# A change to a kernel

A Trainium2 kernel in Tile. Each change is traced through the code before it is run; then its result is given, and at the end why.

## The inputs

From the reference program:

~~~python
kernel_name = 'mk_adj_resnorm_d2_adj_512_c99611'
def setup_inputs(seed: int = 0):
    np.random.seed(seed)
    _w = jnp.asarray
    def _rec_inputs():
        import jax
        import jax.numpy as jnp
        _gk = jax.random.key(seed)
        x = -0.0002928 + 1 * jax.random.normal(jax.random.fold_in(_gk, 1), (128, 128, 512), jnp.float32)
        _a = jax.random.bernoulli(jax.random.fold_in(_gk, 2), 0.125, (128, 128, 128))
        adj = _a
        return x, adj
    x, adj = _rec_inputs()
    def _L0_gnn_setup():
        import jax, jax.numpy as jnp
        import numpy as np
        QUERY_DIM = 512
        HEADS = 4
        DIM_HEAD = 64
        INNER = HEADS * DIM_HEAD
        B, N = (4, 2048)
        key = jax.random.key(seed)
        ks = jax.random.split(key, 6)
        s = 1.0 / np.sqrt(QUERY_DIM)
        x = jax.random.normal(ks[0], (B, N, QUERY_DIM), dtype=jnp.float32)
        adjacency_mask = jax.random.randint(ks[1], (B, N, N), 0, 2) > 0
        Wq = jax.random.normal(ks[2], (QUERY_DIM, INNER), dtype=jnp.float32) * s
        Wk = jax.random.normal(ks[3], (QUERY_DIM, INNER), dtype=jnp.float32) * s
        Wv = jax.random.normal(ks[4], (QUERY_DIM, INNER), dtype=jnp.float32) * s
        Wo = jax.random.normal(ks[5], (INNER, QUERY_DIM), dtype=jnp.float32) * (1.0 / np.sqrt(INNER))
        bo = jnp.zeros((QUERY_DIM,), dtype=jnp.float32)
        return {'x': x, 'adjacency_mask': adjacency_mask, 'Wq': Wq, 'Wk': Wk, 'Wv': Wv, 'Wo': Wo, 'bo': bo}
    _L0_gnn_all = _L0_gnn_setup()
    _L0_gnn_in = {k: v for k, v in _L0_gnn_all.items() if k in ('Wq', 'Wk', 'Wv', 'Wo', 'bo', )}
    del _L0_gnn_all
    def _L1_gnn_setup():
        import jax, jax.numpy as jnp
        import numpy as np
        EMB = 512
        HEADS = 8
        HEAD_DIM = 64
        INNER = HEADS * HEAD_DIM
        B, S = (2, 2048)
        SCALE = HEAD_DIM ** (-0.5)
        MIN_SCORE = -1000000000.0
        LN_EPS = 1e-05
        key = jax.random.key(seed)
        ks = jax.random.split(key, 6)
        x = jax.random.normal(ks[0], (B, S, EMB), dtype=jnp.float32)
        graph_mask = jax.random.uniform(ks[1], (B, S, S)) < 0.05
        gamma = jnp.ones((EMB,), jnp.float32)
        beta = jnp.zeros((EMB,), jnp.float32)
        w_qkv = jax.random.normal(ks[2], (3 * INNER, EMB), jnp.float32) * EMB ** (-0.5)
        w_out = jax.random.normal(ks[3], (EMB, INNER), jnp.float32) * INNER ** (-0.5)
        b_out = jnp.zeros((EMB,), jnp.float32)
        return {'x': x, 'graph_mask': graph_mask, 'gamma': gamma, 'beta': beta, 'w_qkv': w_qkv, 'w_out': w_out, 'b_out': b_out}
    _L1_gnn_all = _L1_gnn_setup()
    _L1_gnn_in = {k: v for k, v in _L1_gnn_all.items() if k in ('gamma', 'beta', 'w_qkv', 'w_out', 'b_out', )}
    del _L1_gnn_all
    return {
        "x": x,
        "adj": adj,
        "L0_gnn_Wq": _L0_gnn_in["Wq"],
        "L0_gnn_Wk": _L0_gnn_in["Wk"],
        "L0_gnn_Wv": _L0_gnn_in["Wv"],
        "L0_gnn_Wo": _L0_gnn_in["Wo"],
        "L0_gnn_bo": _L0_gnn_in["bo"],
        "L1_gnn_gamma": _L1_gnn_in["gamma"],
        "L1_gnn_beta": _L1_gnn_in["beta"],
        "L1_gnn_w_qkv": _L1_gnn_in["w_qkv"],
        "L1_gnn_w_out": _L1_gnn_in["w_out"],
        "L1_gnn_b_out": _L1_gnn_in["b_out"],
    }
~~~

## The kernel

This version passes the check below.

~~~python
from contextlib import ExitStack
import numpy as np
import concourse.bass as bass
import concourse.tile as tile
from concourse import mybir
from concourse._compat import with_exitstack
from concourse.masks import make_identity
F32 = mybir.dt.float32
U8 = mybir.dt.uint8
AF = mybir.ActivationFunctionType
ALU = mybir.AluOpType
AX = mybir.AxisListType
PSUM = bass.MemoryType.PSUM
P = 128
D = 64
G = 2
EPS = 1e-5
NEG0 = -float(np.finfo(np.float32).max)
NEG1 = -1e9
SCALE = D ** -0.5
@with_exitstack
def kernel_body(ctx: ExitStack, tc: tile.TileContext, x, adj, wq, wk, wv, wo, bo,
                            gamma, beta, w_qkv, w_out, b_out, out):
    nc = tc.nc
    B, N, E = x.shape
    KC = E // P
    NG = B // G
    T = G * N
    INNER = (wq.shape[1], w_out.shape[1])
    HEADS = (INNER[0] // D, INNER[1] // D)
    const = ctx.enter_context(tc.tile_pool(name="const", bufs=1))
    one = ctx.enter_context(tc.tile_pool(name="one", bufs=1))
    two = ctx.enter_context(tc.tile_pool(name="two", bufs=2))
    three = ctx.enter_context(tc.tile_pool(name="three", bufs=3))
    six = ctx.enter_context(tc.tile_pool(name="six", bufs=6))
    dram = ctx.enter_context(tc.tile_pool(name="dram", bufs=2, space=bass.MemoryType.DRAM))
    ps_mm = ctx.enter_context(tc.tile_pool(name="ps_mm", bufs=4, space=PSUM))
    ps_st = ctx.enter_context(tc.tile_pool(name="ps_st", bufs=1, space=PSUM))
    ctx.enter_context(tc.manual_schedule())
    def mm_tile(name):
        return ps_mm.tile([P, 512], F32, tag="mm", name=name)
    later, latest = [], []
    def flush(what=later):
        while what:
            what.pop(0)()
    R, M = {}, {}
    spare = []
    def spare_rows(pool, tag, n):
        rows_n = pool.tile([P, n, E], F32, tag=tag, name=f"raw_{tag}_{len(spare)}")
        spare.extend(rows_n[:, i] for i in range(n))
    for i in range(4):
        spare_rows(six, "r", 2)
    for tag, n in (("qk1", 4), ("v1", 2), ("xT1", 2)):
        spare_rows(one, tag, n)
    def load(g):
        if g >= NG:
            return
        R[g] = six.tile([P, G, E], F32, tag="r", name=f"r_{g}")
        M[g] = six.tile([P, G, N], U8, tag="m", name=f"m_{g}")
        nc.sync.dma_start(R[g], x[g * G:(g + 1) * G].rearrange("b n e -> n b e"))
        nc.sync.dma_start(M[g], adj[g * G:(g + 1) * G].rearrange("b i j -> i b j"))
    load(0)
    ident = const.tile([P, P], F32, name="ident")
    make_identity(nc, ident)
    eye = const.tile([P, P], U8, name="eye")
    nc.vector.tensor_copy(eye, ident)
    mhalf = const.tile([P, 4], F32, name="mhalf")
    nc.gpsimd.memset(mhalf, -0.5)
    HF = INNER[0] // 2
    w0 = const.tile([P, KC, 2, 3, HF], F32, name="w0")
    ws0 = const.tile([P, 3, KC // 2, 3, HF], F32, name="ws0")
    for h in range(2):
        for i, w in enumerate((wq, wk, wv)):
            nc.sync.dma_start(w0[:, :, h, i, :], w[:, h * HF:(h + 1) * HF].rearrange("(c p) f -> p c f", p=P))
    load(1)
    wo0 = const.tile([P, INNER[0] // P, E], F32, name="wo0")
    nc.sync.dma_start(wo0, wo.rearrange("(c p) f -> p c f", p=P))
    bias0 = const.tile([P, E], F32, name="bias0")
    nc.sync.dma_start(bias0, bo[None, :].to_broadcast([P, E]))
    bias1 = const.tile([P, E], F32, name="bias1")
    nc.sync.dma_start(bias1, b_out[None, :].to_broadcast([P, E]))
    w1 = const.tile([P, KC, 3 * INNER[1]], F32, name="w1")
    wo1 = const.tile([P, INNER[1] // P, E], F32, name="wo1")
    gb_raw = const.tile([2 * KC, P], F32, name="gb_raw")
    gb = const.tile([P, 2 * KC], F32, name="gb")
    setup = []
    def load_transposed(dst, src, name, scaled=0):
        rows, cols = src.shape
        raws = []
        for r in range(rows // P):
            raw = spare.pop(0)
            nc.sync.dma_start(raw, src[r * P:(r + 1) * P, :])
            raws.append(raw)
        def part(r):
            raw = raws[r]
            pt = mm_tile(f"{name}t_{r}")
            for c in range(cols // P):
                nc.tensor.transpose(pt[:, c * P:(c + 1) * P], raw[:, c * P:(c + 1) * P], ident)
            to = dst[:, :, r * P:(r + 1) * P]
            pt = pt.rearrange("p (c f) -> p c f", f=P)
            if r * P < scaled:
                nc.scalar.activation(to, pt, AF.Copy, scale=SCALE)
            elif r % 2:
                nc.scalar.copy(to, pt)
            else:
                nc.vector.tensor_copy(to, pt)
        setup.extend(lambda r=r: part(r) for r in range(rows // P))
    nc.sync.dma_start(gb_raw[:KC], gamma.rearrange("(c p) -> c p", p=P))
    nc.sync.dma_start(gb_raw[KC:], beta.rearrange("(c p) -> c p", p=P))
    def turn_gamma_beta():
        pt = mm_tile("gb_t")
        nc.tensor.transpose(pt[:, :2 * KC], gb_raw, ident[:2 * KC, :2 * KC])
        nc.vector.tensor_copy(gb, pt[:, :2 * KC])
    I1 = INNER[1]
    KH = KC // 2
    w1qk = w1[:, :, :2 * I1].rearrange("p c (t h f) -> p c t h f", t=2, h=2)
    w1v = w1[:, :, 2 * I1:].rearrange("p c (h f) -> p c h f", h=2)
    wsqk = const.tile([P, 3, KH, 2, I1 // 2], F32, name="wsqk")
    wsv = const.tile([P, 3, KH, I1 // 2], F32, name="wsv")
    def weight_sums(w, ws):
        for c in range(KH):
            if w is w1qk:
                b11, b12 = w[:, c, :, 0], w[:, c, :, 1]
                b21, b22 = w[:, KH + c, :, 0], w[:, KH + c, :, 1]
            else:
                b11, b12 = w[:, c, 0], w[:, c, 1]
                b21, b22 = w[:, KH + c, 0], w[:, KH + c, 1]
            combine(b11, b12, b21, b22, ws[:, 0, c], ws[:, 1, c], ws[:, 2, c])
    def combine(b11, b12, b21, b22, t2, t3, t4):
        nc.vector.tensor_sub(t3, b22, b12)
        nc.vector.tensor_sub(b12, b12, b11)
        nc.vector.tensor_sub(t2, b22, b12)
        nc.vector.tensor_sub(t4, b21, t2)
    def weight_sums_0():
        combine(*(w0[:, c:c + KH, h].rearrange("p c t f -> p c (t f)") for c in (0, KH) for h in range(2)),
                *(ws0[:, i].rearrange("p c t f -> p c (t f)") for i in range(3)))
    WSO = tuple(const.tile([P, 3, i // P // 2, E // 2], F32, name=f"wso{l}") for l, i in enumerate(INNER))
    def weight_sums_out(l):
        hk = INNER[l] // P // 2
        w = (wo0, wo1)[l]
        combine(*(w[:, c:c + hk, h * E // 2:(h + 1) * E // 2] for c in (0, hk) for h in range(2)),
                *(WSO[l][:, i] for i in range(3)))
    load_transposed(w1, w_qkv, "w_qkv", scaled=INNER[1])
    setup.append(turn_gamma_beta)
    load_transposed(wo1, w_out, "w_out")
    WO = (wo0, wo1)
    RATIO, XT, QK, V, QKV = {}, {}, {}, {}, {}
    def put(t, name):
        scr = dram.tile(list(t.shape), F32, tag=name.split("_")[0], name=name)
        nc.sync.dma_start(scr, t)
        return scr
    def fetch(dst, scr):
        src = scr.rearrange("(a r) q x -> r q a x", r=32)
        for q in range(4):
            nc.sync.dma_start(dst[32 * q:32 * q + 32], src[:, q])
    SCR, RAW = {}, {}
    def turn(l, g):
        if not 0 <= g < NG:
            return
        t = one.tile([P, 4, G * KC * 32], F32, tag="turned_in", name=f"turned{l}_{g}")
        for b in range(G):
            nc.vector.transpose(t.rearrange("p a (b c i) -> p a b c i", b=G, c=KC)[:, :, b],
                                R[g][:, b].rearrange("p (c a i) -> p a c i", a=4, i=32))
        SCR[l] = put(t, f"scr{l}_{g}")
    def arrive(l, g):
        if not 0 <= g < NG:
            return
        RAW[l] = one.tile([P, 4, G, KC, 32], F32, tag="raw", name=f"raw{l}_{g}")
        fetch(RAW[l].rearrange("p a b c i -> p a (b c i)"), SCR[l])
    def transposed(g):
        xT = XT[0, g] = one.tile([P, KC, T], F32, tag="xT0", name=f"xT0_{g}")
        for b in range(G):
            pt = mm_tile(f"xt{g}_{b}")
            for c in range(KC):
                nc.tensor.transpose(pt[:, c * N:(c + 1) * N], R[g][:, b, c * P:(c + 1) * P], ident)
            (nc.scalar.copy, nc.vector.tensor_copy)[b](xT[:, :, b * N:(b + 1) * N],
                                                       pt.rearrange("p (c n) -> p c n", c=KC))
        sums(0, g)
    def in_order(g):
        if not 0 <= g < NG:
            return
        xT = XT[0, g] = one.tile([P, KC, T], F32, tag="xT0", name=f"xT0_{g}")
        for b in range(G):
            nc.scalar.copy(xT[:, :, b * N:(b + 1) * N].rearrange("p c (a j) -> p a c j", a=4),
                           RAW[0][:, :, b])
        sums(0, g)
    def finish(g, half):
        if not 0 <= g < NG:
            return
        raw = RAW[1]
        if half == 0:
            XT[1, g] = one.tile([P, KC, T], F32, tag="xT1", name=f"xT1_{g}")
        xT = XT[1, g]
        for c in range(half * KH, (half + 1) * KH):
            nc.scalar.activation(xT[:, c, :].rearrange("p (b a j) -> p b a j", b=G, a=4),
                                 raw[:, :, :, c, :].rearrange("p a b j -> p b a j"),
                                 AF.Identity, bias=gb[:, KC + c:KC + c + 1], scale=gb[:, c:c + 1])
        if half == 1:
            sums(1, g)
    def sums(l, g):
        xs = XS[l, g] = one.tile([P, 4, KH, N], F32, tag=f"xs{l}", name=f"xs{l}_{g}")
        halves_sums(xs, XT[l, g].rearrange("p (h c) (b n) -> p b h c n", h=2, b=2))
    def halves_sums(xs, a):
        s1, s2, s3, s4 = (xs[:, i] for i in range(4))
        for o, a0, a1, op in ((s1, a[:, 1, 0], a[:, 1, 1], ALU.add),
                              (s2, s1, a[:, 0, 0], ALU.subtract),
                              (s4, a[:, 0, 1], s2, ALU.subtract),
                              (s3, a[:, 0, 0], a[:, 1, 0], ALU.subtract)):
            nc.gpsimd.tensor_tensor(o, a0, a1, op=op)
    XS, ACC, EV = {}, {}, {}
    INTO = {1: ("a", True), 2: ("c", True), 6: ("a", False), 5: ("f", True), 7: ("a", False),
            4: ("a", False), 3: ("f", False)}
    def product(kind, g, i):
        if not 0 <= g < NG:
            return
        xT = XT[1, g].rearrange("p (h c) (b n) -> p b h c n", h=2, b=2)
        xs = XS[1, g]
        left = {1: xT[:, 0, 0], 2: xT[:, 0, 1], 3: xs[:, 3], 4: xT[:, 1, 1], 5: xs[:, 0],
                6: xs[:, 1], 7: xs[:, 2]}[i]
        w, ws = (w1qk, wsqk) if kind == "qk" else (w1v, wsv)
        def right(c):
            return {1: lambda: w[:, c, :, 0] if kind == "qk" else w[:, c, 0],
                    2: lambda: w[:, KH + c, :, 0] if kind == "qk" else w[:, KH + c, 0],
                    3: lambda: w[:, KH + c, :, 1] if kind == "qk" else w[:, KH + c, 1],
                    4: lambda: ws[:, 2, c], 5: lambda: w[:, c, :, 1] if kind == "qk" else w[:, c, 1],
                    6: lambda: ws[:, 0, c], 7: lambda: ws[:, 1, c]}[i]()
        which, first = INTO[i]
        if first and which == "c":
            ACC[kind, which] = mm_tile(f"{kind}{which}_{g}")
        elif first:
            ACC[kind, which] = ps_st.tile([P, 512], F32, tag=which, name=f"{kind}{which}_{g}")
        acc = ACC[kind, which]
        if kind == "qk":
            todo = [(acc[:, (t * 2 + j) * P:(t * 2 + j + 1) * P], right(c)[:, t, j * P:(j + 1) * P],
                     left[:, c], c) for t in range(2) for j in range(2) for c in range(KH)]
        else:
            todo = [(acc[:, :I1 // 2], left[:, c], right(c), c) for c in range(KH)]
        for n, (o, lhsT, rhs, c) in enumerate(todo):
            nc.tensor.matmul(o, lhsT, rhs, start=first and n == 0, stop=n == len(todo) - 1,
                             skip_group_check=True)
        taken(kind, g, i, acc)
    def taken(kind, g, i, acc):
        if i == 1:
            if kind == "qk":
                QK[1, g] = one.tile([P, 2 * I1 // P, T], F32, tag="qk1", name=f"qk1_{g}")
            else:
                V[1, g] = one.tile([P, G, I1], F32, tag="v1", name=f"v1_{g}")
        n = 512 if kind == "qk" else I1 // 2
        src = acc[:, :n]
        def whole(b, h):
            if kind == "qk":
                return QK[1, g].rearrange("p (t h j) n -> p t h j n", t=2, h=2)[:, :, h, :, b * N:(b + 1) * N]
            return V[1, g][:, b, h * n:(h + 1) * n]
        def like(ap, b, h):
            return ap.rearrange("p (t j n) -> p t j n", t=2, j=2) if kind == "qk" else ap
        if i in (1, 5, 6):
            e = one.tile([P, 512], F32, tag=f"e{i}", name=f"e{kind}{i}_{g}")[:, :n]
            EV[kind, i] = e
            nc.scalar.copy(e, src)
        elif i == 4:
            nc.scalar.copy(whole(1, 0), like(src, 1, 0))
        elif i in (2, 3, 7):
            b, h, e = {2: (0, 0, 1), 3: (0, 1, 6), 7: (1, 1, 5)}[i]
            nc.vector.tensor_add(whole(b, h), like(src, b, h), like(EV[kind, e], b, h))
    def product_0(g, *which):
        if not 0 <= g < NG:
            return
        xT = XT[0, g].rearrange("p (h c) (b n) -> p b h c n", h=2, b=2)
        xs = XS[0, g]
        for i in which:
            left = {1: xT[:, 0, 0], 2: xT[:, 0, 1], 3: xs[:, 3], 4: xT[:, 1, 1], 5: xs[:, 0],
                    6: xs[:, 1], 7: xs[:, 2]}[i]
            right = {1: w0[:, :KH, 0], 2: w0[:, KH:, 0], 3: w0[:, KH:, 1], 4: ws0[:, 2],
                     5: w0[:, :KH, 1], 6: ws0[:, 0], 7: ws0[:, 1]}[i]
            bank, first = INTO[i]
            if i == 1:
                QKV[g] = two.tile([P, G, 2, 3, P], F32, tag="qkv0", name=f"qkv0_{g}")
            if first and bank == "c":
                ACC[0, bank] = mm_tile(f"c0_{g}")
            elif first:
                ACC[0, bank] = ps_st.tile([P, 512], F32, tag=f"{bank}0", name=f"{bank}0_{g}")
            acc = ACC[0, bank]
            todo = [(t, c) for t in range(3) for c in range(KH)]
            for n, (t, c) in enumerate(todo):
                lhsT, rhs = (right[:, c, t], left[:, c]) if t < 2 else (left[:, c], right[:, c, t])
                nc.tensor.matmul(acc[:, t * P:(t + 1) * P], lhsT, rhs, start=first and n == 0,
                                 stop=n == len(todo) - 1, skip_group_check=True)
            src = acc[:, :3 * P]
            def whole(b, h):
                return QKV[g][:, b, h].rearrange("p t n -> p (t n)")
            if i in (1, 5, 6):
                EV[0, i] = one.tile([P, 3 * P], F32, tag=f"e0_{i}", name=f"e0_{i}_{g}")
                nc.scalar.copy(EV[0, i], src)
            elif i == 4:
                nc.scalar.copy(whole(1, 0), src)
            else:
                b, h, e = {2: (0, 0, 1), 3: (0, 1, 6), 7: (1, 1, 5)}[i]
                nc.vector.tensor_add(whole(b, h), src, EV[0, e])
    def out_product(l, g, *which):
        if not 0 <= g < NG:
            return
        aT, so = AT[l, g], SO[l, g]
        hk = INNER[l] // P // 2
        w, ws = WO[l], WSO[l]
        EH = E // 2
        for i in which:
            left = {1: aT[:, 0, :hk], 2: aT[:, 0, hk:], 3: so[:, 3], 4: aT[:, 1, hk:], 5: so[:, 0],
                    6: so[:, 1], 7: so[:, 2]}[i]
            right = {1: w[:, :hk, :EH], 2: w[:, hk:, :EH], 3: w[:, hk:, EH:], 4: ws[:, 2],
                     5: w[:, :hk, EH:], 6: ws[:, 0], 7: ws[:, 1]}[i]
            bank, first = INTO[i]
            if first and bank == "c":
                ACC["o", bank] = mm_tile(f"oc{l}_{g}")
            elif first:
                ACC["o", bank] = ps_st.tile([P, 512], F32, tag=(bank, f"{bank}0")[l], name=f"o{bank}{l}_{g}")
            acc = ACC["o", bank][:, :EH]
            for c in range(hk):
                nc.tensor.matmul(acc, left[:, c], right[:, c], start=first and c == 0, stop=c == hk - 1,
                                 skip_group_check=True)
            b, h = {1: (0, 0), 2: (0, 0), 6: (0, 1), 3: (0, 1), 5: (1, 1), 7: (1, 1), 4: (1, 0)}[i]
            part = R[g][:, b, h * EH:(h + 1) * EH]
            nc.vector.tensor_add(part, acc, part)
    SM, SUM, NMAX, PT, AT, SO = {}, {}, {}, {}, {}, {}
    def members(k):
        s, b = divmod(k, G)
        return [(l, g, b) for l, g in ((0, s - 1), (1, s - 3)) if 0 <= g < NG]
    def scores(k):
        both = members(k)
        made = []
        for l, g, b in both:
            H_ = HEADS[l]
            ps = [mm_tile(f"sc{l}_{g}_{b}_{s}").rearrange("p (k n) -> p k n", n=N) for s in range(2)]
            t = slice(b * N, (b + 1) * N)
            for h in range(H_):
                r = slice((h % 2) * D, (h % 2 + 1) * D)
                if l == 0:
                    q_, k_ = (QKV[g][r, b, h // 2, i, :] for i in range(2))
                else:
                    q_, k_ = (QK[1, g][r, i * H_ // 2 + h // 2, t] for i in range(2))
                nc.tensor.matmul(ps[h % 2][:, h // 2, :], q_, k_, start=True, stop=True)
            made.append((l, g, b, ps))
        return made
    def with_self(g):
        if 0 <= g < NG:
            nc.vector.tensor_tensor(M[g], M[g], eye[:, None, :].to_broadcast([P, G, N]), op=ALU.max)
    def masked(made, layer):
        for l, g, b, ps in made:
            if l != layer:
                continue
            K = HEADS[l] // 2
            mask = M[g][:, b, :]
            sm = two.tile([P, 2, K, N], F32, tag=f"sm{l}", bufs=1, name=f"sm{l}_{g}_{b}")
            nc.gpsimd.memset(sm, (NEG0, NEG1)[l])
            for s in range(2):
                nc.vector.copy_predicated(sm[:, s], mask[:, None, :].to_broadcast([P, K, N]),
                                          ps[s][:, :K, :])
            nmax = three.tile([P, 2, K], F32, tag=f"nmax{l}", name=f"nmax{l}_{g}_{b}")
            nc.vector.tensor_reduce(nmax, sm, AX.X, ALU.max, negate=True)
            total = three.tile([P, 2, K], F32, tag=f"total{l}", name=f"total{l}_{g}_{b}")
            SM[l, g, b], SUM[l, g, b], NMAX[l, g, b] = sm, total, nmax
    def exps(l, k):
        b = k % G
        g = k // G - (1, 3)[l]
        if not 0 <= g < NG:
            return
        K = HEADS[l] // 2
        sm, nmax, total = SM[l, g, b], NMAX.pop((l, g, b)), SUM[l, g, b]
        for s in range(2):
            for k in range(K):
                nc.scalar.activation(sm[:, s, k, :], sm[:, s, k, :], AF.Exp, bias=nmax[:, s, k:k + 1],
                                     accum_out=total[:, s, k:k + 1])
    def normalised(k):
        for l, g, b in members(k):
            K = HEADS[l] // 2
            sm = SM[l, g, b]
            rec = three.tile([P, 2, K], F32, tag=f"rec{l}", name=f"rec{l}_{g}_{b}")
            nc.vector.reciprocal(rec, SUM.pop((l, g, b)))
            nc.gpsimd.tensor_tensor(sm, sm, rec[:, :, :, None].to_broadcast([P, 2, K, N]),
                                    op=ALU.mult)
    def blocks(k, *layers):
        both = members(k)
        if not both:
            return
        slots = {0: (0, HEADS[0]), 1: (HEADS[0], HEADS[0] + HEADS[1])}
        if 0 in layers:
            SCR["t"] = (one.tile([P, 4, sum(HEADS), 32], F32, tag="turned", name=f"turned_{k}"),
                        one.tile([P, 4, sum(HEADS), 32], F32, tag="pT", bufs=2, name=f"pT_{k}"))
        t, pT = SCR["t"]
        for l, g, b in both:
            if l in layers:
                lo, hi = slots[l]
                sm = SM.pop((l, g, b)).rearrange("p s k (q r) -> p q (s k) r", r=32)
                nc.vector.transpose(t[:, :, lo:hi, :], sm)
                PT[l, g, b] = pT[:, :, lo:hi, :]
        if 1 in layers:
            lo, hi = slots[both[0][0]][0], slots[both[-1][0]][1]
            t, pT = (u[:, :, lo:hi, :].rearrange("p a h i -> p a (h i)") for u in (t, pT))
            SCR["p"] = pT, put(t, f"scrp{hi - lo}_{k}")
    def blocks_direct(k):
        for l, g, b in members(k):
            K = HEADS[l] // 2
            sm = SM.pop((l, g, b))
            pT = one.tile([P, 4, sum(HEADS), 32], F32, tag="pT", bufs=2, name=f"pT_{k}")
            PT[l, g, b] = pT[:, :, :2 * K, :]
            for s in range(2):
                pt = mm_tile(f"pt_{k}_{s}")
                for kk in range(K):
                    nc.tensor.transpose(pt[:, kk * N:(kk + 1) * N], sm[:, s, kk, :], ident)
                (nc.scalar.copy, nc.vector.tensor_copy)[s](
                    pT[:, :, s * K:(s + 1) * K, :].rearrange("p a h r -> p h a r"),
                    pt.rearrange("p (h a r) -> p h a r", h=K, a=4))
    def probs_arrive(k):
        if members(k):
            fetch(*SCR["p"])
    def attend(s):
        for l, g in ((0, s - 2), (1, s - 4)):
            if not 0 <= g < NG:
                continue
            K = HEADS[l] // 2
            aT = AT[l, g] = one.tile([P, G, K, N], F32, tag=f"aT{l}", name=f"aT{l}_{g}")
            for b in range(G):
                pT = PT.pop((l, g, b))
                if l == 1 or b == 0:
                    pm = mm_tile(f"av{l}_{g}_{b}").rearrange("p (k n) -> p k n", n=N)
                for h in range(HEADS[l]):
                    i, kk = h % 2, h // 2
                    o = pm[i * D:(i + 1) * D, (b * K if l == 0 else 0) + kk, :]
                    v = (QKV[g][:, b, kk, 2, i * D:(i + 1) * D] if l == 0
                         else V[1, g][:, b, h * D:(h + 1) * D])
                    nc.tensor.matmul(o.rearrange("p (a r) -> p a r", r=32), v, pT[:, :, i * K + kk, :],
                                     start=True, stop=True)
                if l == 1:
                    nc.scalar.copy(aT[:, b], pm)
                elif b == G - 1:
                    nc.scalar.copy(aT.rearrange("p b k n -> p (b k) n"), pm)
    def out_sums(l, g):
        if not 0 <= g < NG:
            return
        K = HEADS[l] // 2
        so = SO[l, g] = one.tile([P, 4, K // 2, N], F32, tag=("so", "xs0")[l], name=f"so{l}_{g}")
        halves_sums(so, AT[l, g].rearrange("p b (h c) n -> p b h c n", h=2))
    def addend(l, g):
        if not 0 <= g < NG:
            return
        if l == 1:
            for b in range(G):
                nc.scalar.activation(R[g][:, b], R[g][:, b], AF.Copy, scale=RATIO[g][:, b:b + 1])
        nc.gpsimd.tensor_tensor(R[g], R[g], (bias0, bias1)[l][:, None, :].to_broadcast([P, G, E]),
                                op=ALU.add)
    MV = {}
    def stats(l, g, b):
        if not 0 <= g < NG:
            return
        if b == 0:
            MV[l, g] = two.tile([P, G, nc.vector.BN_AGGR_DIM], F32, tag="mv", name=f"mv{l}_{g}")
        st = three.tile([P, nc.vector.BN_STATS_DIM], F32, tag="st", name="st")
        nc.vector.bn_stats(st, R[g][:, b])
        nc.vector.bn_aggr(MV[l, g][:, b], st)
        if b == G - 1:
            roots(l, g)
    def power(l, g, var, n, plus, times=1.0):
        ve = two.tile([P, G], F32, tag=f"ve{n}", name=f"ve{l}{n}_{g}")
        nc.gpsimd.tensor_scalar(ve, var, times, plus, op0=ALU.mult, op1=ALU.add)
        root = two.tile([P, G], F32, tag=f"root{n}", name=f"root{l}{n}_{g}")
        nc.gpsimd.tensor_tensor(root, ve, mhalf[:, :G], op=ALU.pow)
        return ve, root
    def roots(l, g):
        mv = MV[l, g]
        if l == 0:
            ve1, root = power(l, g, mv[:, :, 1], 1, EPS * EPS, 1.0 + EPS)
        else:
            ve1, root = power(l, g, mv[:, :, 1], 1, EPS)
        shift = two.tile([P, G], F32, tag="shift", name=f"shift{l}_{g}")
        nc.gpsimd.tensor_tensor(shift, mv[:, :, 0], root, op=ALU.mult)
        nc.gpsimd.tensor_scalar_mul(shift, shift, -1.0)
        def ratios():
            ratio = RATIO[g] = three.tile([P, G], F32, tag="ratio", bufs=5, name=f"ratio_{g}")
            _, root0 = power(l, g, mv[:, :, 1], 0, EPS)
            nc.gpsimd.tensor_tensor(ratio, ve1, root, op=ALU.mult)
            nc.gpsimd.tensor_tensor(ratio, ratio, root0, op=ALU.mult)
        def norms():
            for b in range(G):
                nc.scalar.activation(R[g][:, b], R[g][:, b], AF.Identity, bias=shift[:, b:b + 1],
                                     scale=root[:, b:b + 1])
            if l == 1:
                nc.sync.dma_start(out[g * G:(g + 1) * G].rearrange("b n e -> n b e"), R[g])
        later.append(norms)
        if l == 0:
            latest.append(ratios)
    def p(kind, g, *which):
        for i in which:
            product(kind, g, i)
    def opening():
        transposed(0)
        nc.scalar.activation(w0[:, :, :, 0, :], w0[:, :, :, 0, :], AF.Copy, scale=SCALE)
        product_0(0, 1, 2)
        weight_sums_0()
        product_0(0, 5, 6, 3)
        made = scores(2)
        masked(made, 0)
        exps(0, 2)
        product_0(0, 7, 4)
        for _ in range(4):
            setup.pop(0)()
        load(2)
        normalised(2)
        transposed(1)
        blocks(2, 0, 1)
        probs_arrive(2)
        made = scores(3)
        masked(made, 0)
        exps(0, 3)
        product_0(1, 1, 5)
        for _ in range(4):
            setup.pop(0)()
        normalised(3)
        blocks(3, 0, 1)
        probs_arrive(3)
        turn(0, 2)
        weight_sums_out(0)
        product_0(1, 2, 6, 3)
        while setup:
            setup.pop(0)()
        product_0(1, 7, 4)
        arrive(0, 2)
        weight_sums(w1qk, wsqk)
        weight_sums(w1v, wsv)
        weight_sums_out(1)
        in_order(2)
    def step(s):
        k = 2 * s
        load(s + 1)
        made = scores(k)
        masked(made, 0)
        masked(made, 1)
        exps(0, k)
        addend(0, s - 2)
        if s == NG + 3:
            addend(1, s - 4)
        with_self(s - 2)
        p("qk", s - 3, 4)
        product_0(s, 1)
        attend(s)
        exps(1, k)
        out_sums(0, s - 2)
        product_0(s, 5, 2)
        out_product(0, s - 2, 1, 5, 2)
        if s < NG:
            normalised(k)
            addend(1, s - 4)
        out_product(0, s - 2, 6)
        product_0(s, 6)
        if s < NG:
            blocks(k, 0)
        out_product(0, s - 2, 3, 7)
        stats(0, s - 2, 0)
        product_0(s, 3)
        out_product(0, s - 2, 4)
        stats(0, s - 2, 1)
        product_0(s, 7)
        p("v", s - 3, 1, 5)
        if s >= NG:
            normalised(k)
            if s < NG + 3:
                addend(1, s - 4)
            blocks(k, 0)
        blocks(k, 1)
        p("v", s - 3, 2)
        flush()
        turn(1, s - 2)
        arrive(1, s - 2)
        probs_arrive(k)
        k += 1
        made = scores(k)
        masked(made, 0)
        p("v", s - 3, 6)
        product_0(s, 4)
        exps(0, k)
        masked(made, 1)
        exps(1, k)
        p("v", s - 3, 3)
        out_sums(1, s - 4)
        flush(latest)
        out_product(1, s - 4, 1, 5, 2)
        p("v", s - 3, 7)
        out_product(1, s - 4, 6, 3)
        finish(s - 2, 0)
        p("v", s - 3, 4)
        normalised(k)
        turn(0, s + 1)
        finish(s - 2, 1)
        out_product(1, s - 4, 7)
        stats(1, s - 4, 0)
        if s < NG + 2:
            blocks(k, 0, 1)
        else:
            blocks_direct(k)
        arrive(0, s + 1)
        if s < NG + 2:
            probs_arrive(k)
        p("qk", s - 2, 1)
        out_product(1, s - 4, 4)
        stats(1, s - 4, 1)
        p("qk", s - 2, 2, 5, 6)
        in_order(s + 1)
        flush()
        p("qk", s - 2, 3, 7)
    opening()
    for s in range(2, NG + 4):
        step(s)
_INS = ['x', 'adj', 'L0_gnn_Wq', 'L0_gnn_Wk', 'L0_gnn_Wv', 'L0_gnn_Wo', 'L0_gnn_bo', 'L1_gnn_gamma',
        'L1_gnn_beta', 'L1_gnn_w_qkv', 'L1_gnn_w_out', 'L1_gnn_b_out']
_OUTS = [((128, 128, 512), 'float32')]
def kernel(**inputs):
    import numpy as _np
    import concourse.bacc as _bacc
    import concourse.tile as _tile
    from concourse import mybir as _mybir
    from concourse.bass_utils import run_bass_kernel_spmd as _run
    nc = _bacc.Bacc("TRN2", target_bir_lowering=False, num_devices=1)
    arrays, args = {}, []
    for name in _INS:
        a = _np.ascontiguousarray(inputs[name])
        arrays[f"in_{name}_dram"] = a
        args.append(nc.dram_tensor(f"in_{name}_dram", a.shape, _mybir.dt.from_np(a.dtype), kind="ExternalInput").ap())
    for i, (shape, dtype) in enumerate(_OUTS):
        dt = _mybir.dt.from_np(_np.dtype(dtype))
        args.append(nc.dram_tensor(f"out_{i}_dram", shape, dt, kind="ExternalOutput").ap())
    with _tile.TileContext(nc) as tc:
        kernel_body(tc, *args)
    r = _run(nc, [arrays], core_ids=[0])
    got = tuple(r.results[0][f"out_{i}_dram"] for i in range(len(_OUTS)))
    return got[0]
~~~

## The check

Each version is built for the chip and then run in the instruction-level simulator with its race detector on. The run must end, and the outputs must be finite and agree with the reference within bounds. A version can fail by a data race, a semaphore race, a deadlock, NaN or inf, wrong values, a read of memory that it has not written, or a refusal by the build. The simulator fills memory that was never written with NaN and refuses most reads of bytes that still belong to an earlier tile. Tile gives a tile its slot at its first write; tiles of one tag take their slots in the order in which the code first writes them, while other ready work may be reordered; a deadlock over slots is found when the kernel is built. The race detector takes semaphore waits and drains, with what follows from them, as order. Queue order serves between TensorE's matmuls and transposes, except in the row-tile case below; on another engine it does not order a compute instruction's write after an earlier compute instruction's read, whatever the distance. It also counts as data races, when nothing orders them, two engines on one PSUM bank and 32-partition quadrant, reads included; two matmuls from different row tiles of one tiling mode into one bank and quadrant; and two Pool instructions in which different Q7 cores both read or both write the same 16 partitions, the cores being counted from each operand's start partition. A wait on an engine's compute instruction covers its earlier compute instructions. Most reads of SBUF or PSUM bytes last written under another tensor's name are refused, padding included.

## Change 1, to the kernel above

~~~diff
--- before.py
+++ after.py
@@ -127,9 +127,9 @@
                 b21, b22 = w[:, KH + c, 0], w[:, KH + c, 1]
             combine(b11, b12, b21, b22, ws[:, 0, c], ws[:, 1, c], ws[:, 2, c])
     def combine(b11, b12, b21, b22, t2, t3, t4):
-        nc.vector.tensor_sub(t3, b22, b12)
         nc.vector.tensor_sub(b12, b12, b11)
         nc.vector.tensor_sub(t2, b22, b12)
+        nc.vector.tensor_sub(t3, t2, b11)
         nc.vector.tensor_sub(t4, b21, t2)
     def weight_sums_0():
         combine(*(w0[:, c:c + KH, h].rearrange("p c t f -> p c (t f)") for c in (0, KH) for h in range(2)),
@@ -197,6 +197,20 @@
                                  AF.Identity, bias=gb[:, KC + c:KC + c + 1], scale=gb[:, c:c + 1])
         if half == 1:
             sums(1, g)
+    def finish_direct(g):
+        xT = XT[1, g] = one.tile([P, KC, T], F32, tag="xT1", name=f"xT1_{g}")
+        for b in range(G):
+            pt = mm_tile(f"ht{g}_{b}")
+            for c in range(KC):
+                nc.tensor.transpose(pt[:, c * N:(c + 1) * N], R[g][:, b, c * P:(c + 1) * P], ident)
+            for c in range(KC):
+                o, i = xT[:, c, b * N:(b + 1) * N], pt[:, c * N:(c + 1) * N]
+                scale, bias = gb[:, c:c + 1], gb[:, KC + c:KC + c + 1]
+                if b == 0:
+                    nc.scalar.activation(o, i, AF.Identity, bias=bias, scale=scale)
+                else:
+                    nc.vector.tensor_scalar(o, i, scale, bias, op0=ALU.mult, op1=ALU.add)
+        sums(1, g)
     def sums(l, g):
         xs = XS[l, g] = one.tile([P, 4, KH, N], F32, tag=f"xs{l}", name=f"xs{l}_{g}")
         halves_sums(xs, XT[l, g].rearrange("p (h c) (b n) -> p b h c n", h=2, b=2))
@@ -312,7 +326,8 @@
             if first and bank == "c":
                 ACC["o", bank] = mm_tile(f"oc{l}_{g}")
             elif first:
-                ACC["o", bank] = ps_st.tile([P, 512], F32, tag=(bank, f"{bank}0")[l], name=f"o{bank}{l}_{g}")
+                ACC["o", bank] = ps_st.tile([P, 512], F32, tag=(bank, f"{bank}0")[l == 1 or g >= NG - 2],
+                                          name=f"o{bank}{l}_{g}")
             acc = ACC["o", bank][:, :EH]
             for c in range(hk):
                 nc.tensor.matmul(acc, left[:, c], right[:, c], start=first and c == 0, stop=c == hk - 1,
@@ -395,7 +410,7 @@
         if 1 in layers:
             lo, hi = slots[both[0][0]][0], slots[both[-1][0]][1]
             t, pT = (u[:, :, lo:hi, :].rearrange("p a h i -> p a (h i)") for u in (t, pT))
-            SCR["p"] = pT, put(t, f"scrp{hi - lo}_{k}")
+            SCR["p", k] = pT, put(t, f"scrp{hi - lo}_{k}")
     def blocks_direct(k):
         for l, g, b in members(k):
             K = HEADS[l] // 2
@@ -411,7 +426,7 @@
                     pt.rearrange("p (h a r) -> p h a r", h=K, a=4))
     def probs_arrive(k):
         if members(k):
-            fetch(*SCR["p"])
+            fetch(*SCR.pop(("p", k)))
     def attend(s):
         for l, g in ((0, s - 2), (1, s - 4)):
             if not 0 <= g < NG:
@@ -492,103 +507,119 @@
             product(kind, g, i)
     def opening():
         transposed(0)
-        nc.scalar.activation(w0[:, :, :, 0, :], w0[:, :, :, 0, :], AF.Copy, scale=SCALE)
-        product_0(0, 1, 2)
+        for h in range(2):
+            nc.scalar.activation(w0[:, :, h, 0, :], w0[:, :, h, 0, :], AF.Copy, scale=SCALE)
+        product_0(0, 1)
         weight_sums_0()
-        product_0(0, 5, 6, 3)
+        product_0(0, 2, 5, 6, 3)
         made = scores(2)
         masked(made, 0)
         exps(0, 2)
         product_0(0, 7, 4)
+        normalised(2)
+        blocks(2, 0, 1)
+        made = scores(3)
+        masked(made, 0)
+        exps(0, 3)
         for _ in range(4):
             setup.pop(0)()
         load(2)
-        normalised(2)
         transposed(1)
-        blocks(2, 0, 1)
+        product_0(1, 1, 5)
+        normalised(3)
+        blocks(3, 0, 1)
         probs_arrive(2)
-        made = scores(3)
-        masked(made, 0)
-        exps(0, 3)
-        product_0(1, 1, 5)
+        probs_arrive(3)
         for _ in range(4):
             setup.pop(0)()
-        normalised(3)
-        blocks(3, 0, 1)
-        probs_arrive(3)
-        turn(0, 2)
-        weight_sums_out(0)
         product_0(1, 2, 6, 3)
         while setup:
             setup.pop(0)()
+        weight_sums_out(0)
         product_0(1, 7, 4)
-        arrive(0, 2)
-        weight_sums(w1qk, wsqk)
-        weight_sums(w1v, wsv)
-        weight_sums_out(1)
-        in_order(2)
+        transposed(2)
     def step(s):
         k = 2 * s
+        direct = s in (2, NG, NG + 1)
         load(s + 1)
         made = scores(k)
         masked(made, 0)
         masked(made, 1)
         exps(0, k)
         addend(0, s - 2)
-        if s == NG + 3:
-            addend(1, s - 4)
         with_self(s - 2)
         p("qk", s - 3, 4)
         product_0(s, 1)
         attend(s)
         exps(1, k)
         out_sums(0, s - 2)
+        if s >= NG:
+            out_sums(1, s - 4)
         product_0(s, 5, 2)
         out_product(0, s - 2, 1, 5, 2)
         if s < NG:
             normalised(k)
             addend(1, s - 4)
-        out_product(0, s - 2, 6)
-        product_0(s, 6)
-        if s < NG:
+            out_product(0, s - 2, 6)
+            product_0(s, 6)
             blocks(k, 0)
-        out_product(0, s - 2, 3, 7)
-        stats(0, s - 2, 0)
-        product_0(s, 3)
-        out_product(0, s - 2, 4)
-        stats(0, s - 2, 1)
-        product_0(s, 7)
-        p("v", s - 3, 1, 5)
-        if s >= NG:
+            out_product(0, s - 2, 3, 7)
+            stats(0, s - 2, 0)
+            product_0(s, 3)
+            out_product(0, s - 2, 4)
+            stats(0, s - 2, 1)
+            product_0(s, 7)
+            p("v", s - 3, 1)
+            blocks(k, 1)
+            p("v", s - 3, 2)
+            flush()
+            p("v", s - 3, 5)
+        else:
+            p("v", s - 3, 1)
+            out_product(0, s - 2, 6, 3)
+            p("v", s - 3, 2)
+            out_product(0, s - 2, 7)
+            stats(0, s - 2, 0)
+            p("v", s - 3, 5)
+            out_product(0, s - 2, 4)
+            stats(0, s - 2, 1)
             normalised(k)
             if s < NG + 3:
                 addend(1, s - 4)
-            blocks(k, 0)
-        blocks(k, 1)
-        p("v", s - 3, 2)
-        flush()
-        turn(1, s - 2)
-        arrive(1, s - 2)
-        probs_arrive(k)
+            flush()
+            blocks(k, 0, 1)
+        if not direct:
+            turn(1, s - 2)
+            arrive(1, s - 2)
         k += 1
         made = scores(k)
         masked(made, 0)
+        if s == 2:
+            weight_sums(w1qk, wsqk)
         p("v", s - 3, 6)
         product_0(s, 4)
+        if direct:
+            finish_direct(s - 2)
         exps(0, k)
         masked(made, 1)
         exps(1, k)
         p("v", s - 3, 3)
-        out_sums(1, s - 4)
+        if s < NG:
+            out_sums(1, s - 4)
+        if s == NG + 2:
+            addend(1, NG - 1)
         flush(latest)
         out_product(1, s - 4, 1, 5, 2)
         p("v", s - 3, 7)
         out_product(1, s - 4, 6, 3)
-        finish(s - 2, 0)
+        if not direct:
+            finish(s - 2, 0)
         p("v", s - 3, 4)
         normalised(k)
         turn(0, s + 1)
-        finish(s - 2, 1)
+        probs_arrive(k - 1)
+        if not direct:
+            finish(s - 2, 1)
         out_product(1, s - 4, 7)
         stats(1, s - 4, 0)
         if s < NG + 2:
@@ -603,8 +634,12 @@
         stats(1, s - 4, 1)
         p("qk", s - 2, 2, 5, 6)
         in_order(s + 1)
-        flush()
+        if s != NG + 2:
+            flush()
         p("qk", s - 2, 3, 7)
+        if s == 2:
+            weight_sums(w1v, wsv)
+            weight_sums_out(1)
     opening()
     for s in range(2, NG + 4):
         step(s)
~~~

### Trace

**Step 1, the hunks.**
- `combine`: t3 now comes from t2 and b11, after b12 is overwritten.
- `finish_direct(g)` is new. It touches tags xT1 and xs1 (one slot each), two "mm" banks, R, gb and ident.
- `out_product`: layer 0 uses PSUM tags a0/f0 when g >= NG-2.
- `SCR["p"]` is now keyed by k and popped in `probs_arrive`.
- `opening` is reordered. `turn/arrive/in_order` for group 2 become `transposed(2)`, and the layer 1 weight sums leave.
- `step`: `direct` for s in (2, 64, 65), since NG=64. The s>=NG branch, `out_sums(1)`, `addend(1)`, `probs_arrive(k-1)` and the last flush move, and the weight sums land at s==2.

**Step 2, the algebra of `combine`.** The new order makes b12' = b12-b11, t2 = b22-b12', then t3 = t2-b11 = b22-b12+b11-b11 = b22-b12, the former value up to fp32 rounding. t4 = b21-t2 is unchanged. Does any product read the old b12? `product_0(0, 1)` reads `w0[:, :KH, 0]`, which is b11. Products 2, 5, 6 and 3 come after `weight_sums_0()`, and 5 reads b12', as before. Scaling each h separately still covers both halves of q before the sums. The values hold.

**Step 3, opening, raw rows.** Tag "r" has six slots: r_0, r_1 and four raw tiles, by first write. `load(2)` follows four `setup.pop(0)()` calls, so two raw tiles are already read out. Twelve w_qkv parts, gamma/beta and four w_out parts are all consumed by `while setup`, so w1, wo1 and gb are written before step 2. The raw rows in qk1, v1 and xT1 are free then too.

**Step 4, opening, probabilities.** `blocks(2, 0, 1)` puts scrp4_2 and `blocks(3, 0, 1)` puts scrp4_3. The two fetches follow. `turned_3` reuses the single turned slot after the first put has read it. sm0 is transposed before `masked` for k=3 rewrites it. pT_2 and pT_3 take two slots until `attend(2)`. `transposed(2)` writes xT0_2 after `product_0(1, 7, 4)`, the last reader of xT0_1. R[2] is loaded. Step 2 then turns group 3 as usual.

**Step 5, SCR keys.** Even k: the put is in `blocks(k, 1)` or `blocks(k, 0, 1)`, and the fetch is `probs_arrive(k - 1)` after k += 1. Odd k: put and fetch happen only for s < NG+2; at s=66 `blocks_direct` serves. At s=67 `members` is empty, so no pop occurs. The fetch into pT comes after `attend(s)`, which frees both older pT tiles. No missing key.

**Step 6, PSUM tags a, f, a0, f0.** In a middle trip, s=30, qk product 4 ends use of "a", out_product(0) uses a/f through `out_product(0, s - 2, 4)`, and v 1 comes after. v 5 moves behind the flush, still before v 3. At s=64 and s=65 `product_0` returns at once, so a0/f0 are free, and out_product(0, 62/63) interleaves with v in a/f. out_product(1) claims a0/f0 only later, past out_product(0)'s 4. The bank orders 1,6,7,4 and 5,3 hold in every listing, and product 6 precedes 3 so its e-copy exists.

**Step 7, stats.** At s=64, `stats(0, s - 2, 0)` follows products 1, 2, 6 and 3, which make both halves of b=0. b=1 follows 5, 7 and 4. Complete.

**Step 8, `finish_direct` operands.** R is read after `flush()`, so it is normalised. The transposes are fp32 into one bank each. ScalarE evacuates b=0 and VectorE b=1, on separate banks. `tensor_scalar` has one PSUM tensor input and two fp32 [P,1] scalars from gb. The feature order c*P+p matches w1. Legal and correct.

**Step 9, the single xT1 slot at s=64.** `finish_direct(62)` stands before `p("v", s - 3, 3)`, 7 and 4, and v 4 reads `xT[:, 1, 1]` of xT1_61. Can the write of xT1_62 get its slot? It must follow v 4 on TensorE. v 4 writes bank "a" after v 7's VectorE add, which the code places behind `finish_direct`'s VectorE `tensor_scalar`. If VectorE kept strict code order, this would be a cycle: `tensor_scalar` waits on v 4, v 4 on the add, and the add stands behind `tensor_scalar`. The passing version also wrote xT1 ahead of v 4, but only on ScalarE, with v 7's add already issued, so it does not decide the point.

**Step 10, whether that cycle binds.** By the stated rule, only first writes within one tag keep code order, and other ready work may be reordered. v 3, v 7 and v 4 first-write no xT1 or xs1 tile. Their inputs (xs1_61, xT1_61, e5, e6) exist, so they may pass the blocked writes. Held meanwhile are two "mm" banks from `pt`, while layer 1's scores hold the other two until `masked(made, 1)`, whose sm memset and copies are ready work. `oc1` takes a bank after that. None of these needs xT1_62. The xs1 write by `sums(1, g)` waits on v 3 and v 7 only. `tc.manual_schedule()` may restrict reordering; its body is not printed, so this stays the open risk. At s=2 there is no group -1, so nothing blocks.

**Step 11, "mm" count elsewhere.** `scores` takes four banks with both layers, and `masked(made, 0)` returns two before `finish_direct`. That is exactly enough.

**Step 12, tail.** At s>=64 `out_sums(1, s - 4)` uses tag xs0. The last product_0 reader was in step 63 and `in_order(64)` returns, so the slot is free. `attend(s)` makes AT first. `addend(1, 63)` at s=66 needs RATIO[63], made by `flush(latest)` at s=65. It is skipped at s=67 by `s < NG + 3`, so it is not applied twice. The flush omitted at s=66 leaves `norms` for group 62 to the flush in step 67. Group 63's runs at the end of step 67. The mv, root and shift tags have two slots, enough for both.

**Step 13, moved weight sums.** `weight_sums(w1qk, wsqk)` at s=2 precedes `p("qk", 0, 1)`. w1v and wso1 are done at the end of step 2, ahead of v in step 3 and out_product(1, 0) in step 4.

**Step 14, weighing.** Values, tags and keys close. The riskiest new access is `finish_direct`'s xT1 write ahead of v 3, 7 and 4 at s=64 and 65; it closes if the add line of `taken` may overtake the blocked `tensor_scalar`, as the stated reordering allows. The forecast is a pass, with a build-time deadlock as the main alternative.

Verdict before the run: it passes the check (chance of passing: 60 in 100).

### Result

The version deadlocked.

~~~text
DeadlockException: Deadlock detected!
Tile xT1_62_27713 (needed by I-27719, InstActivation from kernel.py::210) is waiting for a slot of tag 'xT1' of pool 'one' (bufs=1); all of that tag's slots are held by xT1_61_27411.
Tile oc1_60_27774 (needed by I-27775, InstMatmult from kernel.py::333) is waiting for a slot of tag 'mm' of pool 'ps_mm' (bufs=4); all of that tag's slots are held by ht62_0_27714, ht62_1_27723, sc1_61_1_0_27692, sc1_61_1_1_27693.
If the tiles on a line above must be live at the same time, raise bufs= for their tag or give some of them another tag.
  line 664, in kernel: with _tile.TileContext(nc) as tc:
~~~

## Trying a fix

Step 9 found this fault: `xT1_62` lacks the slot of `xT1_61` because `finish_direct(62)` precedes v 4. Step 10's escape fails, since the two `ht62` and two `sc1_61_1` banks also block `oc1_60`. The repair must place the call after v 4.

~~~diff
--- before.py
+++ after.py
@@ -599,6 +599,4 @@
         p("v", s - 3, 6)
         product_0(s, 4)
-        if direct:
-            finish_direct(s - 2)
         exps(0, k)
         masked(made, 1)
@@ -616,4 +614,6 @@
             finish(s - 2, 0)
         p("v", s - 3, 4)
+        if direct:
+            finish_direct(s - 2)
         normalised(k)
         turn(0, s + 1)
~~~

After v 4, every reader of `xT1_61` and `xs1_61` stands earlier in the code, and so do the evacuations that free the `sc1_61_1` and `oc1_60` banks. The two `ht` tiles therefore fit in "mm". `R[62]` is normalised by then, and `p("qk", s - 2, 1)` still follows. No tile is added. The same move serves steps 2 and 65. The tail after step 64 has not been built yet and remains the main risk. Chance of passing: 88 in 100.

The patched version passed the check.

The pass confirms that calling `finish_direct` after v 4 removes the cycle through step 67; the patched version was not run on a chip. The patch cures the fault and keeps the direct path, but gives up the place ahead of `exps(0, k)`. The try's "must" was too strong: by the printed order, a call just before v 4, where `finish(s - 2, 0)` stands, has v 7's add and `masked(made, 1)` ahead of it and would not close this cycle. That place was not run. At s=2 the later call is more order than needed, since every "v" product of group -1 returns at once.

## Why change 1 failed

The deciding rule is in the message: a tile waits until its tag's slot is released. That engine order kept later work from passing is inferred from `tc.manual_schedule()` and the tiles still held. In the passing kernel `finish` also stands before v 4, but it reads `RAW[1]` in SBUF and holds no "mm" bank, and `masked(made, 1)` and v 7, with its add, stand ahead of it.

On a chip. The build stops while the instructions are being ordered, so no program exists and nothing reaches a chip.

The trace in hindsight. Step 10 dismissed the wait that step 9 had found: "they may pass the blocked writes", leaning on reordering although the kernel enters `tc.manual_schedule()`. It also said "None of these needs xT1_62", yet both `pt` tiles are freed only by reads that write xT1_62, and oc1_60 precedes v 7 and v 4 in TensorE's code order.

Step 10 further claimed that the xs1 write "waits on v 3 and v 7 only". `sums(1, g)` reads `XT[l, g]`, so it waits on xT1_62 as well, and the sm memset follows it on Pool. Calling the memset and copies "ready work" was therefore wrong in printed order: the copies also stand behind `tensor_scalar` on VectorE.

Step 11's "exactly enough" stopped at `finish_direct` and left out the fifth claimant, oc1_60. Counting two ht, two sc1 and one oc1 against `bufs=4`, and noting that `masked(made, 1)`, which frees the sc1 pair, is printed behind `finish_direct`, would have shown the cycle. Step 14's "it closes if the add line of `taken` may overtake" asked for too little, since oc1_60 stops TensorE before v 7's matmuls and that add then has no input. The patched version passed with the call moved at s=65 as well.

To carry over. When a new writer of a one-slot tag is placed ahead of that slot's last reader, list every bank it holds and every instruction printed behind it on its engines while it waits, and check whether that reader, or any instruction before it on the reader's engine, needs one of those banks or one of those instructions. Under `manual_schedule`, do not dismiss such a cycle by assuming that later work overtakes.
